# A change to a kernel

A Trainium2 kernel in Tile. Each change is traced through the code before it is run; then its result is given, and at the end why.

## The inputs

The reference program's inputs, by name, type and shape:

~~~text
x: float32 [16, 128, 1024]
ctx_4096: float32 [16, 128, 1024]
L0_xattn_Wq: float32 [1024, 1024]
L0_xattn_bq: float32 [1024]
L0_xattn_Wk: float32 [1024, 256]
L0_xattn_bk: float32 [256]
L0_xattn_Wv: float32 [1024, 256]
L0_xattn_bv: float32 [256]
L0_xattn_Wo: float32 [1024, 1024]
L0_xattn_bo: float32 [1024]
L0_ffn_kernel: bool [1024, 1024]
L0_ffn_scale: float32 []
~~~

## The kernel

This version passes the check below.

~~~python
import math
from contextlib import ExitStack
import concourse.bass as bass
import concourse.tile as tile
from concourse import mybir
from concourse.masks import make_identity
from concourse._compat import with_exitstack
FP = mybir.dt.float32
FR = mybir.dt.float32r
U8 = mybir.dt.uint8
AF = mybir.ActivationFunctionType
ALU = mybir.AluOpType
AX = mybir.AxisListType
PSUM = bass.MemoryType.PSUM
P = 128
EPS = 1e-5
FRACTION_EXC = 0.8
class Stream:
    def __init__(self):
        self.queue, self.events, self.now, self.n = [], [], 0.0, 0
    def add(self, *gens):
        self.queue.extend(gens)
    def later(self, us, fn):
        self.n += 1
        self.events.append((self.now + us, self.n, fn))
    def due(self):
        while self.events and min(self.events)[0] <= self.now:
            event = min(self.events)
            self.events.remove(event)
            self.now += event[2]() or 0.0
    def drain(self):
        while self.queue:
            self.due()
            try:
                self.now += next(self.queue[0])
            except StopIteration:
                self.queue.pop(0)
        while self.events:
            event = min(self.events)
            self.events.remove(event)
            self.now += event[2]() or 0.0
def mixed(dense, light):
    for us in dense:
        yield us
        yield next(light, 0.0)
    yield from light
@with_exitstack
def kernel_body(
    ctx: ExitStack,
    tc: tile.TileContext,
    x: bass.AP,
    key_value: bass.AP,
    Wq: bass.AP,
    bq: bass.AP,
    Wk: bass.AP,
    bk: bass.AP,
    Wv: bass.AP,
    bv: bass.AP,
    Wo: bass.AP,
    bo: bass.AP,
    ffn_w: bass.AP,
    ffn_scale: bass.AP,
    out: bass.AP,
):
    nc = tc.nc
    B, S, D = x.shape
    KV = Wk.shape[1]
    F = ffn_w.shape[1]
    HD = 32
    NG = D // KV
    NI = P // HD
    NA = KV // P
    NC = D // P
    GB = 2
    T = GB * S
    HALF = 512
    assert S == P and F == D and NG == NI and NC == NA * NG
    n_exc = round(D * FRACTION_EXC)
    w_inh = -FRACTION_EXC / (1.0 - FRACTION_EXC)
    scale = 1.0 / math.sqrt(HD)
    const = ctx.enter_context(tc.tile_pool(name="const", bufs=1))
    work = ctx.enter_context(tc.tile_pool(name="work", bufs=1))
    small = ctx.enter_context(tc.tile_pool(name="small", bufs=4))
    ps_mm = ctx.enter_context(tc.tile_pool(name="ps_mm", bufs=2, space=PSUM))
    ps_tp = ctx.enter_context(tc.tile_pool(name="ps_tp", bufs=2, space=PSUM))
    ps_sc = ctx.enter_context(tc.tile_pool(name="ps_sc", bufs=4, space=PSUM))
    ident = const.tile([P, P], FP, name="ident")
    make_identity(nc, ident)
    minus_half = const.tile([P, 1], FP, name="minus_half")
    nc.gpsimd.memset(minus_half, -0.5)
    wk_sb = const.tile([P, NC, KV], FP, name="wk_sb")
    wv_sb = const.tile([P, NC, KV], FP, name="wv_sb")
    wq_sb = const.tile([P, NA, NC, HALF], FP, name="wq_sb")
    wo_sb = const.tile([P, NA, NG, D], FP, name="wo_sb")
    wf_sb = const.tile([P, NC, F], FR, name="wf_sb")
    bqT = const.tile([P, NA, NG], FP, name="bqT")
    bkT = const.tile([P, NA], FP, name="bkT")
    bv_b = const.tile([P, KV], FP, name="bv_b")
    bo_b = const.tile([P, D], FP, name="bo_b")
    fscale = const.tile([P, 1], FP, name="fscale")
    xs, xns, cs = {}, {}, {}
    def load_ctx(b):
        c_t = work.tile([P, D], FP, tag="ctx", name=f"ctx{b}", bufs=2)
        nc.sync.dma_start(out=c_t, in_=key_value[b])
        cs[b] = c_t
    def load_x(b):
        x_t = work.tile([P, D], FP, tag="xn", name=f"xn{b}", bufs=2)
        nc.sync.dma_start(out=x_t, in_=x[b])
        xns[b] = x_t
    def load_residual(b):
        x_t = work.tile([P, D], FP, tag="x", name=f"x{b}", bufs=3)
        nc.sync.dma_start(out=x_t, in_=x[b])
        nc.gpsimd.tensor_add(x_t, x_t, bo_b)
        xs[b] = x_t
    load_ctx(0)
    nc.sync.dma_start(out=wk_sb, in_=Wk.rearrange("(c p) n -> p c n", p=P))
    load_ctx(1)
    nc.sync.dma_start(out=wv_sb, in_=Wv.rearrange("(c p) n -> p c n", p=P))
    load_x(0)
    load_x(1)
    nc.gpsimd.dma_start(out=bkT, in_=bk)
    nc.gpsimd.dma_start(out=bv_b, in_=bv.partition_broadcast(P))
    nc.gpsimd.dma_start(out=bqT, in_=bq.rearrange("p (a g) -> p a g", a=NA))
    nc.gpsimd.dma_start(out=bo_b, in_=bo.partition_broadcast(P))
    nc.gpsimd.dma_start(out=fscale, in_=ffn_scale.partition_broadcast(P))
    bqs = const.tile([P, NA, NG], FP, name="bqs")
    for a in range(NA):
        nc.sync.dma_start(
            out=wq_sb[:, a],
            in_=Wq.rearrange("(c p) n -> p c n", p=P)[:, :, a * HALF : (a + 1) * HALF],
        )
    for a in range(NA):
        nc.sync.dma_start(
            out=wo_sb[:, a], in_=Wo.rearrange("(a g p) n -> p a g n", g=NG, p=P)[:, a]
        )
    raws = []
    def load_ffn():
        fw = ffn_w.rearrange("(c p) n -> p c n", p=P)
        for h in range(2):
            raw = work.tile([P, NC // 2, F], U8, tag="x", name=f"raw{h}", bufs=3)
            nc.sync.dma_start(out=raw, in_=fw[:, h * NC // 2 : (h + 1) * NC // 2])
            raws.append(raw)
    def convert_ffn():
        row_w = const.tile([P, 1], FP, name="row_w")
        nc.gpsimd.memset(row_w, 1.0)
        nc.gpsimd.affine_select(
            out=row_w,
            in_=row_w,
            compare_op=ALU.is_ge,
            fill=w_inh,
            base=n_exc % P - 1,
            pattern=[[0, 1]],
            channel_multiplier=-1,
        )
        for c in range(NC):
            raw = raws[c // (NC // 2)][:, c % (NC // 2)]
            if (c + 1) * P <= n_exc:
                nc.gpsimd.tensor_copy(wf_sb[:, c], raw)
            elif c * P >= n_exc:
                nc.vector.tensor_scalar_mul(wf_sb[:, c], raw, w_inh)
            else:
                nc.vector.tensor_scalar_mul(wf_sb[:, c], raw, row_w)
    def half_stats(stats, src, k):
        nc.vector.bn_stats(stats[:, k], src[:, k * HALF : (k + 1) * HALF])
    def normalize(dst, src, stats, name):
        mv = small.tile([P, 2], FP, tag="mv", name=f"mv_{name}")
        nc.vector.bn_aggr(mv, stats)
        ve = small.tile([P, 1], FP, tag="ve", name=f"ve_{name}")
        nc.vector.tensor_scalar_add(ve, mv[:, 1:2], EPS)
        rstd = small.tile([P, 1], FP, tag="rstd", name=f"rs_{name}")
        nc.gpsimd.tensor_tensor(rstd, ve, minus_half, ALU.pow)
        nc.vector.tensor_scalar(dst, src, mv[:, 0:1], rstd, ALU.subtract, ALU.mult)
    def new_stats(name):
        return small.tile([P, D // HALF, 6], FP, tag="stats", name=f"st_{name}")
    def transpose_to(dst, src, cols, name):
        for h in range(NC // 4):
            tp = ps_tp.tile([P, 4, P], FP, tag="tp", name=f"tp_{name}_{h}")
            for j in range(4):
                c = 4 * h + j
                nc.tensor.transpose(tp[:, j], src[:, c * P : (c + 1) * P], ident)
            if h % 2 == 0:
                nc.scalar.copy(dst[:, 4 * h : 4 * h + 4, cols], tp)
            else:
                nc.vector.tensor_copy(dst[:, 4 * h : 4 * h + 4, cols], tp)
            yield 0.45
    def accumulate(mm, pairs):
        n = len(pairs)
        for k, (lhsT, rhs) in enumerate(pairs):
            nc.tensor.matmul(mm, lhsT=lhsT, rhs=rhs, start=k == 0, stop=k == n - 1)
            if k % 2 == 1 and k < n - 1:
                yield 2 * rhs.shape[-1] / 600
    cTs, xTs, kTs, vs, qTs = {}, {}, {}, {}, {}
    def prep_ctx(grp):
        cT = work.tile([P, NC, T], FP, tag="cT", name=f"cT{grp}", bufs=1)
        cTs[grp] = cT
        for j in range(GB):
            src = cs.pop(grp * GB + j)
            yield from transpose_to(cT, src, slice(j * S, (j + 1) * S), f"c{grp}_{j}")
    def norm_x(b):
        stats = new_stats(f"a{b}")
        for k in range(D // HALF):
            half_stats(stats, xns[b], k)
        normalize(xns[b], xns[b], stats, f"a{b}")
    def prep_x(grp):
        xTs[grp] = work.tile([P, NC, T], FP, tag="xT", name=f"xT{grp}", bufs=1)
        for j in range(GB):
            b = grp * GB + j
            yield from transpose_to(xTs[grp], xns.pop(b), slice(j * S, (j + 1) * S), f"x{b}")
    def prep_k(grp):
        kT = work.tile([P, NA, T], FP, tag="kT", name=f"kT{grp}", bufs=2)
        kTs[grp] = kT
        for a in range(NA):
            mm = ps_mm.tile([P, T], FP, tag="mm", name=f"k_{grp}_{a}")
            yield from accumulate(
                mm, [(wk_sb[:, c, a * P : (a + 1) * P], cTs[grp][:, c]) for c in range(NC)]
            )
            nc.scalar.activation(kT[:, a], mm, AF.Identity, bias=bkT[:, a : a + 1])
            yield 0.85
    def prep_v(grp):
        for j in range(GB):
            b = grp * GB + j
            v = work.tile([P, KV], FP, tag="v", name=f"v{b}", bufs=4)
            mm = ps_mm.tile([P, KV], FP, tag="mm", name=f"v_{b}")
            yield from accumulate(
                mm, [(cTs[grp][:, c, j * S : (j + 1) * S], wv_sb[:, c]) for c in range(NC)]
            )
            nc.vector.tensor_add(v, mm, bv_b)
            vs[b] = v
            yield 0.85
    def prep_q(grp, a):
        qT = work.tile([P, NG, T], FP, tag="qT", name=f"qT{grp}_{a}", bufs=2)
        qTs[grp, a] = qT
        for g in range(NG):
            mm = ps_mm.tile([P, T], FP, tag="mm", name=f"q_{grp}_{a}_{g}")
            yield from accumulate(
                mm, [(wq_sb[:, a, c, g * P : (g + 1) * P], xTs[grp][:, c]) for c in range(NC)]
            )
            if g % 2 == 0:
                nc.scalar.activation(
                    qT[:, g], mm, AF.Identity, bias=bqs[:, a, g : g + 1], scale=scale
                )
            else:
                nc.vector.tensor_scalar(
                    qT[:, g], mm, scale, bqs[:, a, g : g + 1], ALU.mult, ALU.add
                )
            yield 0.85
    yTs = {}
    def scores(b, a):
        grp, cols = b // GB, slice(b % GB * S, (b % GB + 1) * S)
        qT, kT = qTs[grp, a], kTs[grp]
        tiles = [ps_sc.tile([P, NG, S], FP, tag="sc", name=f"sc_{b}_{a}_{i}") for i in range(NI)]
        for g in range(NG):
            for i in range(NI):
                rows = slice(i * HD, (i + 1) * HD)
                nc.tensor.matmul(
                    tiles[i][:, g],
                    lhsT=qT[rows, g, cols],
                    rhs=kT[rows, a, cols],
                    start=True,
                    stop=True,
                )
        return tiles
    def exponentials(b, a, i, tile_):
        n = f"{b}_{a}_{i}"
        negm = small.tile([P, NG], FP, tag="negm", name=f"negm_{n}")
        nc.vector.tensor_reduce(negm, tile_, AX.X, ALU.max, negate=True)
        p = work.tile([P, NG, S], FP, tag="p", name=f"p_{n}", bufs=4)
        total = small.tile([P, NG], FP, tag="total", name=f"total_{n}")
        for g in range(NG):
            nc.scalar.activation(
                p[:, g],
                tile_[:, g],
                AF.Exp,
                bias=negm[:, g : g + 1],
                accum_out=total[:, g : g + 1],
            )
        return p, total
    def divide(b, a, i, p, total):
        inv = small.tile([P, NG], FP, tag="inv", name=f"inv_{b}_{a}_{i}")
        nc.vector.reciprocal(inv, total)
        nc.vector.tensor_mul(p, p, inv.unsqueeze(2).to_broadcast([P, NG, S]))
    def turn(b, a, i, p):
        tp = ps_tp.tile([P, NG, S], FP, tag="tp", name=f"tpp_{b}_{a}_{i}")
        for g in range(NG):
            nc.tensor.transpose(tp[:, g], p[:, g], ident)
        pt = work.tile([P, NG, S], FP, tag="pt", name=f"pt_{b}_{a}_{i}", bufs=4)
        if i % 2 == 0:
            nc.scalar.copy(pt, tp)
        else:
            nc.vector.tensor_copy(pt, tp)
        return pt
    def weighted(b, a, pts):
        mm = ps_mm.tile([P, NG, S], FP, tag="mm", name=f"av_{b}_{a}")
        for i in range(NI):
            h = a * NI + i
            nc.tensor.matmul(
                mm[i * HD : (i + 1) * HD],
                lhsT=vs[b][:, h * HD : (h + 1) * HD],
                rhs=pts[i],
                start=True,
                stop=True,
            )
        if a == 0:
            yTs[b] = work.tile([P, NA, NG, S], FP, tag="yT", name=f"yT{b}", bufs=1)
        nc.vector.tensor_copy(yTs[b][:, a], mm)
    x2Ts, x2ns = {}, {}
    def out_proj(b):
        yT, x_t = yTs.pop(b), xs[b]
        stats = new_stats(f"f{b}")
        for h in range(D // HALF):
            cut = slice(h * HALF, (h + 1) * HALF)
            mm = ps_mm.tile([P, HALF], FP, tag="mm", name=f"o_{b}_{h}")
            yield from accumulate(
                mm, [(yT[:, c // NG, c % NG], wo_sb[:, c // NG, c % NG, cut]) for c in range(NC)]
            )
            nc.vector.tensor_add(x_t[:, cut], mm, x_t[:, cut])
            half_stats(stats, x_t, h)
            yield 1.7
        x2n = work.tile([P, D], FP, tag="xn", name=f"x2n{b}", bufs=2)
        normalize(x2n, x_t, stats, f"f{b}")
        x2ns[b] = x2n
    def ffn_transpose(b):
        hi = work.tile([P, NC, S], FR, tag="x2h", name=f"x2h{b}", bufs=1)
        lo = work.tile([P, NC, S], FR, tag="x2l", name=f"x2l{b}", bufs=1)
        src = x2ns.pop(b)
        x2Ts[b] = (lo, hi)
        for h in range(NC // 4):
            tp = ps_tp.tile([P, 4, P], FP, tag="tp", name=f"tp_f{b}_{h}")
            for j in range(4):
                c = 4 * h + j
                nc.tensor.transpose(tp[:, j], src[:, c * P : (c + 1) * P], ident)
            cut = slice(4 * h, 4 * h + 4)
            nc.scalar.copy(hi[:, cut], tp)
            nc.vector.tensor_tensor(lo[:, cut], tp, hi[:, cut], ALU.subtract)
            yield 0.45
    def ffn(b):
        parts, x_t = x2Ts.pop(b), xs.pop(b)
        for h in range(F // HALF):
            cut = slice(h * HALF, (h + 1) * HALF)
            mm = ps_mm.tile([P, HALF], FP, tag="mm", name=f"f_{b}_{h}")
            pairs = [(part[:, c], wf_sb[:, c, cut]) for c in range(NC) for part in parts]
            for us in accumulate(mm, pairs):
                yield us / 4
            nc.vector.scalar_tensor_tensor(
                x_t[:, cut], mm, fscale, x_t[:, cut], ALU.mult, ALU.add
            )
            yield 0.43
        nc.gpsimd.dma_start(out=out[b], in_=x_t)
    with tc.manual_schedule():
        stream = Stream()
        stream.add(prep_ctx(0), prep_k(0))
        stream.drain()
        nc.vector.tensor_scalar_mul(bqs, bqT, scale)
        for j in range(GB):
            norm_x(j)
        stream.add(prep_v(0), prep_x(0), prep_q(0, 0))
        stream.drain()
        def attend(b, a):
            tiles = scores(b, a)
            stream.now += 1.2
            pts = [None] * NI
            for i in range(NI):
                at = 0.7 + 2.4 * i
                def first(i=i):
                    p, total = exponentials(b, a, i, tiles[i])
                    stream.later(2.3, lambda: divide(b, a, i, p, total))
                    def third():
                        pts[i] = turn(b, a, i, p)
                        return 0.45
                    stream.later(4.0, third)
                stream.later(at, first)
            return pts
        NGRP = B // GB
        order = [(b, a) for b in range(B) for a in range(NA)]
        for s, (b, a) in enumerate(order):
            pts = attend(b, a)
            grp, q = b // GB, b % GB * NA + a
            nxt = grp + 1
            more = nxt < NGRP
            if q == 0:
                light = iter(())
                if more:
                    load_ctx(nxt * GB)
                    load_ctx(nxt * GB + 1)
                    light = prep_ctx(nxt)
                if b == 0:
                    load_ffn()
                    stream.later(12.0, convert_ffn)
                load_residual(b)
                if b > 0:
                    stream.add(mixed(out_proj(b - 1), light), prep_q(grp, 1), ffn_transpose(b - 1))
                else:
                    stream.add(light, prep_q(grp, 1))
            elif q == 1:
                if b > 0:
                    stream.add(ffn(b - 1))
                if more:
                    stream.add(prep_k(nxt))
                    load_x(nxt * GB)
                    load_x(nxt * GB + 1)
                    stream.later(9.0, lambda b=nxt * GB: norm_x(b))
            elif q == 2:
                load_residual(b)
                if more:
                    norm_x(nxt * GB + 1)
                    stream.add(mixed(out_proj(b - 1), prep_x(nxt)), prep_v(nxt))
                else:
                    stream.add(out_proj(b - 1))
                stream.add(ffn_transpose(b - 1))
            else:
                stream.add(ffn(b - 1))
                if more:
                    stream.add(prep_q(nxt, 0))
            stream.drain()
            weighted(b, a, pts)
            stream.now += 1.0
        stream.add(out_proj(B - 1), ffn_transpose(B - 1), ffn(B - 1))
        stream.drain()
_INS = [
    "x",
    "ctx_4096",
    "L0_xattn_Wq",
    "L0_xattn_bq",
    "L0_xattn_Wk",
    "L0_xattn_bk",
    "L0_xattn_Wv",
    "L0_xattn_bv",
    "L0_xattn_Wo",
    "L0_xattn_bo",
    "L0_ffn_kernel",
    "L0_ffn_scale",
]
_OUTS = [((16, 128, 1024), "float32")]
def kernel(**inputs):
    import numpy as _np
    import concourse.bacc as _bacc
    import concourse.tile as _tile
    from concourse import mybir as _mybir
    from concourse.bass_utils import run_bass_kernel_spmd as _run
    nc = _bacc.Bacc("TRN2", target_bir_lowering=False, num_devices=1)
    arrays, args = {}, []
    for name in _INS:
        a = _np.ascontiguousarray(inputs[name])
        if name == "L0_xattn_Wq":
            a = _np.ascontiguousarray(a.reshape(1024, 2, 4, 4, 32).transpose(0, 1, 3, 2, 4)).reshape(1024, 1024)
        elif name == "L0_xattn_bq":
            a = _np.ascontiguousarray(a.reshape(2, 4, 4, 32).transpose(1, 3, 0, 2)).reshape(128, 8)
        elif name == "L0_xattn_bk":
            a = _np.ascontiguousarray(a.reshape(2, 128).transpose(1, 0))
        elif name == "L0_xattn_Wo":
            a = _np.ascontiguousarray(a.reshape(2, 4, 4, 32, 1024).transpose(0, 2, 1, 3, 4)).reshape(1024, 1024)
        arrays[f"in_{name}_dram"] = a
        args.append(nc.dram_tensor(f"in_{name}_dram", a.shape, _mybir.dt.from_np(a.dtype), kind="ExternalInput").ap())
    for i, (shape, dtype) in enumerate(_OUTS):
        dt = _mybir.dt.from_np(_np.dtype(dtype))
        args.append(nc.dram_tensor(f"out_{i}_dram", shape, dt, kind="ExternalOutput").ap())
    with _tile.TileContext(nc) as tc:
        kernel_body(tc, *args)
    r = _run(nc, [arrays], core_ids=[0])
    got = tuple(r.results[0][f"out_{i}_dram"] for i in range(len(_OUTS)))
    return got[0]
~~~

## The check

Each version is built for the chip and then run in the instruction-level simulator with its race detector on. The run must end, and the outputs must be finite and agree with the reference within bounds. A version can fail by a data race, a semaphore race, a deadlock, NaN or inf, wrong values, a read of memory that it has not written, or a refusal by the build. The simulator fills memory that was never written with NaN and refuses most reads of bytes that still belong to an earlier tile. Tile gives a tile its slot at its first write; tiles of one tag take their slots in the order in which the code first writes them, while other ready work may be reordered; a deadlock over slots is found when the kernel is built.

## Change 1, to the kernel above

~~~diff
--- before.py
+++ after.py
@@ -110,8 +110,13 @@
     def load_residual(b):
         x_t = work.tile([P, D], FP, tag="x", name=f"x{b}", bufs=3)
         nc.sync.dma_start(out=x_t, in_=x[b])
-        nc.gpsimd.tensor_add(x_t, x_t, bo_b)
         xs[b] = x_t
+        for k in range(4):
+            cut = slice(k * D // 4, (k + 1) * D // 4)
+            stream.later(
+                6.0 + 4.0 * k,
+                lambda cut=cut: nc.gpsimd.tensor_add(x_t[:, cut], x_t[:, cut], bo_b[:, cut]) and None,
+            )
     load_ctx(0)
     nc.sync.dma_start(out=wk_sb, in_=Wk.rearrange("(c p) n -> p c n", p=P))
     load_ctx(1)
@@ -172,17 +177,6 @@
         nc.vector.tensor_scalar(dst, src, mv[:, 0:1], rstd, ALU.subtract, ALU.mult)
     def new_stats(name):
         return small.tile([P, D // HALF, 6], FP, tag="stats", name=f"st_{name}")
-    def transpose_to(dst, src, cols, name):
-        for h in range(NC // 4):
-            tp = ps_tp.tile([P, 4, P], FP, tag="tp", name=f"tp_{name}_{h}")
-            for j in range(4):
-                c = 4 * h + j
-                nc.tensor.transpose(tp[:, j], src[:, c * P : (c + 1) * P], ident)
-            if h % 2 == 0:
-                nc.scalar.copy(dst[:, 4 * h : 4 * h + 4, cols], tp)
-            else:
-                nc.vector.tensor_copy(dst[:, 4 * h : 4 * h + 4, cols], tp)
-            yield 0.45
     def accumulate(mm, pairs):
         n = len(pairs)
         for k, (lhsT, rhs) in enumerate(pairs):
@@ -190,29 +184,42 @@
             if k % 2 == 1 and k < n - 1:
                 yield 2 * rhs.shape[-1] / 600
     cTs, xTs, kTs, vs, qTs = {}, {}, {}, {}, {}
+    HC = NC // 2
+    def turned(store, srcs, grp, h, name):
+        tT = work.tile([P, HC, T], FP, tag="tT", name=f"{name}T{grp}_{h}", bufs=3)
+        store[grp, h] = tT
+        for j in range(GB):
+            b = grp * GB + j
+            src = srcs.pop(b) if h == 1 else srcs[b]
+            tp = ps_tp.tile([P, HC, P], FP, tag="tp", name=f"tp_{name}{b}_{h}")
+            for c in range(HC):
+                at = (h * HC + c) * P
+                nc.tensor.transpose(tp[:, c], src[:, at : at + P], ident)
+            dst = tT[:, :, j * S : (j + 1) * S]
+            if j == 0:
+                nc.scalar.copy(dst, tp)
+            else:
+                nc.vector.tensor_copy(dst, tp)
+            yield 0.45
     def prep_ctx(grp):
-        cT = work.tile([P, NC, T], FP, tag="cT", name=f"cT{grp}", bufs=1)
-        cTs[grp] = cT
-        for j in range(GB):
-            src = cs.pop(grp * GB + j)
-            yield from transpose_to(cT, src, slice(j * S, (j + 1) * S), f"c{grp}_{j}")
+        for h in range(2):
+            yield from turned(cTs, cs, grp, h, "c")
+    def prep_x(grp, h):
+        yield from turned(xTs, xns, grp, h, "x")
+    def chunk(store, grp, c):
+        return store[grp, c // HC][:, c % HC]
     def norm_x(b):
         stats = new_stats(f"a{b}")
         for k in range(D // HALF):
             half_stats(stats, xns[b], k)
         normalize(xns[b], xns[b], stats, f"a{b}")
-    def prep_x(grp):
-        xTs[grp] = work.tile([P, NC, T], FP, tag="xT", name=f"xT{grp}", bufs=1)
-        for j in range(GB):
-            b = grp * GB + j
-            yield from transpose_to(xTs[grp], xns.pop(b), slice(j * S, (j + 1) * S), f"x{b}")
     def prep_k(grp):
         kT = work.tile([P, NA, T], FP, tag="kT", name=f"kT{grp}", bufs=2)
         kTs[grp] = kT
         for a in range(NA):
             mm = ps_mm.tile([P, T], FP, tag="mm", name=f"k_{grp}_{a}")
             yield from accumulate(
-                mm, [(wk_sb[:, c, a * P : (a + 1) * P], cTs[grp][:, c]) for c in range(NC)]
+                mm, [(wk_sb[:, c, a * P : (a + 1) * P], chunk(cTs, grp, c)) for c in range(NC)]
             )
             nc.scalar.activation(kT[:, a], mm, AF.Identity, bias=bkT[:, a : a + 1])
             yield 0.85
@@ -222,7 +229,7 @@
             v = work.tile([P, KV], FP, tag="v", name=f"v{b}", bufs=4)
             mm = ps_mm.tile([P, KV], FP, tag="mm", name=f"v_{b}")
             yield from accumulate(
-                mm, [(cTs[grp][:, c, j * S : (j + 1) * S], wv_sb[:, c]) for c in range(NC)]
+                mm, [(chunk(cTs, grp, c)[:, j * S : (j + 1) * S], wv_sb[:, c]) for c in range(NC)]
             )
             nc.vector.tensor_add(v, mm, bv_b)
             vs[b] = v
@@ -233,7 +240,7 @@
         for g in range(NG):
             mm = ps_mm.tile([P, T], FP, tag="mm", name=f"q_{grp}_{a}_{g}")
             yield from accumulate(
-                mm, [(wq_sb[:, a, c, g * P : (g + 1) * P], xTs[grp][:, c]) for c in range(NC)]
+                mm, [(wq_sb[:, a, c, g * P : (g + 1) * P], chunk(xTs, grp, c)) for c in range(NC)]
             )
             if g % 2 == 0:
                 nc.scalar.activation(
@@ -301,24 +308,25 @@
                 stop=True,
             )
         if a == 0:
-            yTs[b] = work.tile([P, NA, NG, S], FP, tag="yT", name=f"yT{b}", bufs=1)
+            yTs[b] = work.tile([P, NA, NG, S], FP, tag="yT", name=f"yT{b}", bufs=2)
         nc.vector.tensor_copy(yTs[b][:, a], mm)
-    x2Ts, x2ns = {}, {}
-    def out_proj(b):
-        yT, x_t = yTs.pop(b), xs[b]
-        stats = new_stats(f"f{b}")
-        for h in range(D // HALF):
-            cut = slice(h * HALF, (h + 1) * HALF)
-            mm = ps_mm.tile([P, HALF], FP, tag="mm", name=f"o_{b}_{h}")
-            yield from accumulate(
-                mm, [(yT[:, c // NG, c % NG], wo_sb[:, c // NG, c % NG, cut]) for c in range(NC)]
-            )
-            nc.vector.tensor_add(x_t[:, cut], mm, x_t[:, cut])
-            half_stats(stats, x_t, h)
-            yield 1.7
-        x2n = work.tile([P, D], FP, tag="xn", name=f"x2n{b}", bufs=2)
-        normalize(x2n, x_t, stats, f"f{b}")
-        x2ns[b] = x2n
+    x2Ts, x2ns, x2stats = {}, {}, {}
+    def out_proj(b, h):
+        yT, x_t = yTs[b], xs[b]
+        if h == 0:
+            x2stats[b] = new_stats(f"f{b}")
+        cut = slice(h * HALF, (h + 1) * HALF)
+        mm = ps_mm.tile([P, HALF], FP, tag="mm", name=f"o_{b}_{h}")
+        yield from accumulate(
+            mm, [(yT[:, c // NG, c % NG], wo_sb[:, c // NG, c % NG, cut]) for c in range(NC)]
+        )
+        nc.vector.tensor_add(x_t[:, cut], mm, x_t[:, cut])
+        stream.later(1.0, lambda: half_stats(x2stats[b], x_t, h) and None)
+        if h == 1:
+            x2n = work.tile([P, D], FP, tag="xn", name=f"x2n{b}", bufs=2)
+            x2ns[b] = x2n
+            stream.later(2.5, lambda: normalize(x2n, x_t, x2stats.pop(b), f"f{b}"))
+        yield 1.7
     def ffn_transpose(b):
         hi = work.tile([P, NC, S], FR, tag="x2h", name=f"x2h{b}", bufs=1)
         lo = work.tile([P, NC, S], FR, tag="x2l", name=f"x2l{b}", bufs=1)
@@ -346,6 +354,21 @@
             )
             yield 0.43
         nc.gpsimd.dma_start(out=out[b], in_=x_t)
+    def attend(b, a, length):
+        tiles = scores(b, a)
+        stream.now += 1.2
+        pts = [None] * NI
+        for i in range(NI):
+            def first(i=i):
+                p, total = exponentials(b, a, i, tiles[i])
+                stream.later(2.3, lambda: divide(b, a, i, p, total))
+                def third():
+                    pts[i] = turn(b, a, i, p)
+                    return 0.45
+                stream.later(length / 2 - 3.0, third)
+            stream.later(0.7 + 2.4 * i, first)
+        return pts
+    nothing = iter(())
     with tc.manual_schedule():
         stream = Stream()
         stream.add(prep_ctx(0), prep_k(0))
@@ -353,68 +376,72 @@
         nc.vector.tensor_scalar_mul(bqs, bqT, scale)
         for j in range(GB):
             norm_x(j)
-        stream.add(prep_v(0), prep_x(0), prep_q(0, 0))
+        stream.add(prep_v(0), prep_x(0, 0), prep_x(0, 1), prep_q(0, 0))
         stream.drain()
-        def attend(b, a):
-            tiles = scores(b, a)
-            stream.now += 1.2
-            pts = [None] * NI
-            for i in range(NI):
-                at = 0.7 + 2.4 * i
-                def first(i=i):
-                    p, total = exponentials(b, a, i, tiles[i])
-                    stream.later(2.3, lambda: divide(b, a, i, p, total))
-                    def third():
-                        pts[i] = turn(b, a, i, p)
-                        return 0.45
-                    stream.later(4.0, third)
-                stream.later(at, first)
-            return pts
         NGRP = B // GB
-        order = [(b, a) for b in range(B) for a in range(NA)]
-        for s, (b, a) in enumerate(order):
-            pts = attend(b, a)
-            grp, q = b // GB, b % GB * NA + a
-            nxt = grp + 1
-            more = nxt < NGRP
-            if q == 0:
-                light = iter(())
-                if more:
-                    load_ctx(nxt * GB)
-                    load_ctx(nxt * GB + 1)
-                    light = prep_ctx(nxt)
-                if b == 0:
-                    load_ffn()
-                    stream.later(12.0, convert_ffn)
-                load_residual(b)
-                if b > 0:
-                    stream.add(mixed(out_proj(b - 1), light), prep_q(grp, 1), ffn_transpose(b - 1))
+        for grp in range(NGRP):
+            b0, b1, nxt = grp * GB, grp * GB + 1, grp + 1
+            p0, p1 = b0 - 2, b0 - 1
+            first, more = grp == 0, nxt < NGRP
+            for q in range(2 * NA):
+                b, a = grp * GB + q % GB, q // GB
+                pts = attend(b, a, 22.0 if more else 15.0)
+                if q == 0:
+                    if first:
+                        load_ffn()
+                        stream.later(12.0, convert_ffn)
+                        stream.add(prep_q(grp, 1))
+                    else:
+                        stream.add(out_proj(p0, 1), out_proj(p1, 0))
+                        stream.add(mixed(out_proj(p1, 1), ffn_transpose(p0)) if more else nothing)
+                    if more:
+                        load_ctx(nxt * GB)
+                        load_ctx(nxt * GB + 1)
+                elif q == 1:
+                    if first:
+                        stream.add(prep_ctx(nxt), prep_k(nxt))
+                    elif more:
+                        stream.add(prep_q(grp, 1), mixed(ffn(p0), prep_ctx(nxt)))
+                    else:
+                        stream.add(mixed(prep_q(grp, 1), ffn_transpose(p0)))
+                    load_residual(b0)
+                elif q == 2:
+                    if more:
+                        load_x(nxt * GB)
+                        load_x(nxt * GB + 1)
+                        stream.later(9.0, lambda: norm_x(nxt * GB))
+                        stream.later(15.0, lambda: norm_x(nxt * GB + 1))
+                        if first:
+                            stream.add(prep_v(nxt))
+                        else:
+                            stream.add(
+                                mixed(prep_k(nxt), ffn_transpose(p1)), prep_v(nxt), ffn(p1)
+                            )
+                    else:
+                        stream.add(ffn(p0), out_proj(p1, 1))
+                    if more:
+                        load_residual(b1)
+                elif more:
+                    stream.add(
+                        prep_x(nxt, 0),
+                        mixed(out_proj(b0, 0), prep_x(nxt, 1)),
+                        prep_q(nxt, 0),
+                    )
                 else:
-                    stream.add(light, prep_q(grp, 1))
-            elif q == 1:
-                if b > 0:
-                    stream.add(ffn(b - 1))
-                if more:
-                    stream.add(prep_k(nxt))
-                    load_x(nxt * GB)
-                    load_x(nxt * GB + 1)
-                    stream.later(9.0, lambda b=nxt * GB: norm_x(b))
-            elif q == 2:
-                load_residual(b)
-                if more:
-                    norm_x(nxt * GB + 1)
-                    stream.add(mixed(out_proj(b - 1), prep_x(nxt)), prep_v(nxt))
-                else:
-                    stream.add(out_proj(b - 1))
-                stream.add(ffn_transpose(b - 1))
-            else:
-                stream.add(ffn(b - 1))
-                if more:
-                    stream.add(prep_q(nxt, 0))
-            stream.drain()
-            weighted(b, a, pts)
-            stream.now += 1.0
-        stream.add(out_proj(B - 1), ffn_transpose(B - 1), ffn(B - 1))
+                    load_residual(b1)
+                    stream.add(
+                        mixed(out_proj(b0, 0), ffn_transpose(p1)), out_proj(b0, 1), ffn(p1)
+                    )
+                stream.drain()
+                weighted(b, a, pts)
+                stream.now += 1.0
+        stream.add(
+            out_proj(b1, 0),
+            mixed(out_proj(b1, 1), ffn_transpose(b0)),
+            ffn(b0),
+            ffn_transpose(b1),
+            ffn(b1),
+        )
         stream.drain()
 _INS = [
     "x",
~~~

### Trace

1. The diff, in order.
- `load_residual`: one GpSimd add becomes four quarter adds, queued at 6, 10, 14 and 18 µs; tag `x`, 3 slots.
- `transpose_to` is removed. `turned` writes half tiles `[P, 4, 256]` of tag `tT`, 3 slots, through PSUM tag `tp`; `chunk` maps c to (half, c % 4). `prep_k`, `prep_v` and `prep_q` read through it.
- `yT` goes from 1 slot to 2.
- `out_proj(b, h)` does one half. Statistics sit in `x2stats`; statistics and normalisation become events.
- `attend` gains `length`, which delays the turn.
- The main loop is reordered to (b0,0), (b1,0), (b0,1), (b1,1), with a separate plan for the last group.

2. Space and constants. B=16, D=1024, NC=8, HC=4, T=256, NA=2. Old `cT` plus `xT` was 16 KiB per partition; three `tT` tiles of 4×256×4 = 4 KiB make 12 KiB. `yT` goes from 4 to 8 KiB. The sum is unchanged. A `tp` tile is 4×128×4 = 2 KiB, one bank, as before.

3. Does `chunk` find what `turned` stored? `store[grp, h] = tT` covers chunks h*4..h*4+3, since `at = (h * HC + c) * P`. Chunk 5 is half 1, index 1. The source is popped only at h == 1. Both column halves j=0,1 are written. Indices agree.

4. `tT`, three slots. Start: c0_0, c0_1, x0_0; then x0_1 needs c0_0, last read by `prep_v(0)`, which precedes it in `stream.add(prep_v(0), prep_x(0, 0), ...)`. Group 0 q1: c1_0 takes c0_1's slot; c1_1 takes that of x0_0, done after `prep_q(0,1)` in q0. q3: x1_0 takes x0_1's slot, x1_1 takes c1_0's after `prep_v(1)` in q2. A middle group: `prep_q(grp, 1)` stands before `mixed(ffn(p0), prep_ctx(nxt))`, so the old x halves are released first. Closed.

5. Tag `x`, three slots. raw0 and raw1 are converted in q0 of group 0; x0 arrives in q1, x1 in q2. In group 1 x2 comes in q1 (free slot) and x3 in q2, after `ffn(0)` in q1. In the last group x14 arrives in q1 while x12 and x13 live, and x15 in q3 after `ffn(12)` in q2. The quarter adds drain in the step that loads the tile; x14's first `out_proj` is in q3 and x15's in the tail. `lambda cut=cut` binds each slice, and `x_t` is local to the call. Operands are SBUF, legal for GpSimd.

6. Are statistics ready before use? `half_stats` fires at +1.0 and `normalize` at +2.5, while `ffn_transpose(p0)` starts only after `out_proj(p1, 0)`, 6.8 µs of yields. The h=0 half is always added earlier, and its event is due before the h=1 normalisation. `x2stats.pop(b)` occurs last. `half_stats` returns None, so `and None` is harmless.

7. Tag `xn`, two slots. Group 1: x2n0 and x2n1 in q0. In q2 `load_x(4)` takes x2n0's slot, released in q0; `load_x(5)` needs that of x2n1, whose readers are in `mixed(prep_k(nxt), ffn_transpose(p1))`, written after the load. Is that a cycle? The load waits on the sync queue. The transposes need x2n1 (ready), x2h (released by `ffn(0)` in q1) and `tp`. The only compute in q2 needing `load_x(5)` is `norm_x(5)` at 15 µs, emitted after the transposes, which finish early in `prep_k`'s 6.8 µs. Later sync work is `load_residual(b1)`, not needed by them. No cycle.

8. Other tags. `v` has 4: v2,v3 are written in q2 while v0,v1 live. `kT` 2: kT of the previous group is finished. `qT` 2: `prep_q(nxt,0)` in q3 follows scores of (b1,0) in q1. `p`, `pt` 4 per step; the turn at +8.0 or +4.5 follows the divide at +2.3. `ctx` is released in q1 before the next q0. Closed.

9. `yT`, two slots, in a middle group: yT(b0) is first written at the end of q0 by `nc.vector.tensor_copy(yTs[b][:, a], mm)`. By then `out_proj(p0, 1)` has read yT(p0). yT(b1) is first written at the end of q1; `out_proj(p1, 1)` ran in q0 under `if more`. Two are live; closed there.

10. The same in the last group, grp=7, p0=12, p1=13, b0=14, b1=15. q0: `out_proj(p0, 1), out_proj(p1, 0)`, then `nothing`, so yT13 still has a reader to come. End of q0: yT14 takes yT12's slot. q1 has only `mixed(prep_q(grp, 1), ffn_transpose(p0))`. End of q1: `weighted(15, 0)` first writes yT15. yT13 is held until `stream.add(ffn(p0), out_proj(p1, 1))` in q2, and yT14 to the tail's predecessor, q3. Three live tiles, two slots: the VectorE copy into yT15 must wait for work written after it.

11. Can that work proceed past the waiting copy? In q2 PE runs `scores(14,1)`, `ffn(12)`, then `out_proj(13,1)`. `av_15_0` keeps one of two `mm` banks, as its only reader is the waiting copy. `f_12_0` takes the other. `f_12_1` needs a bank; f_12_0 is released by VectorE's `scalar_tensor_tensor`, written after the copy. VectorE is an in-order queue (the Trainium skill calls it strict FIFO), so with the written order kept it never reaches that instruction. Chain: copy → yT13's release → `out_proj(13,1)` → PE past `f_12_1` → `scalar_tensor_tensor` → behind the copy. The q2 `tensor_reduce` for the scores is stuck likewise. This is a cycle.

12. Could reordering escape it? If the builder moved later ready VectorE work ahead of the copy, one `mm` bank would suffice and yT13 would be released. The block stands under `tc.manual_schedule()`, whose name speaks for the written order; its rule is not printed. That is the remaining doubt.

13. Weighing: operands, indices, values and space close. The one fault is the last group's third live `yT`, because `out_proj(p1, 1)` moved to q2 while `weighted(b1, 0)` stays in q1. It would be met at build time as a slot deadlock. The forecast is a deadlock.

Verdict before the run: it deadlocks (chance of passing: 20 in 100).

### Result

The version deadlocked.

~~~text
DeadlockException: Deadlock detected!
Tile x15_6049 (needed by I-6050, InstDMACopy from kernel.py::112) is waiting for a slot of tag 'x' of pool 'work' (bufs=3); all of that tag's slots are held by x12_4993, x13_5206, x14_5733.
Tile yT15_5873 (needed by I-5874, InstTensorCopy from kernel.py::312) is waiting for a slot of tag 'yT' of pool 'work' (bufs=2); all of that tag's slots are held by yT13_5180, yT14_5711.
Tile f_12_1_5932 (needed by I-5933, InstMatmult from kernel.py::183) is waiting for a slot of tag 'mm' of pool 'ps_mm' (bufs=2); all of that tag's slots are held by av_15_0_5868, f_12_0_5895.
If the tiles on a line above must be live at the same time, raise bufs= for their tag or give some of them another tag.
  line 484, in kernel: with _tile.TileContext(nc) as tc:
~~~

## Trying a fix

Steps 10 and 11 found this: yT15_5873 waits on yT13_5180 and yT14_5711, and f_12_1_5932 on av_15_0_5868 and f_12_0_5895. The x15_6049 line follows, since x12_4993 needs `ffn(p0)`. `out_proj(p1, 1)` belongs in q1; a third `yT` slot costs scarce SBUF.

~~~diff
--- before.py
+++ after.py
@@ -404,5 +404,5 @@
                         stream.add(prep_q(grp, 1), mixed(ffn(p0), prep_ctx(nxt)))
                     else:
-                        stream.add(mixed(prep_q(grp, 1), ffn_transpose(p0)))
+                        stream.add(mixed(prep_q(grp, 1), ffn_transpose(p0)), out_proj(p1, 1))
                     load_residual(b0)
                 elif q == 2:
@@ -419,5 +419,5 @@
                             )
                     else:
-                        stream.add(ffn(p0), out_proj(p1, 1))
+                        stream.add(ffn(p0))
                     if more:
                         load_residual(b1)
~~~

The q1 drain emits `out_proj(13, 1)` before `weighted(15, 0)`, so yT13's last reader precedes yT15's first write and two slots suffice. x2n13 lives until q3 beside x2n12, filling both `xn` slots; x2n14 comes after x2n12's transposes. Space is unchanged. `ffn(12)` in q2 then frees x12 for x15. A hidden fault later in the last group or in the simulator remains possible, but none shows in the code. Chance of passing: 88 in 100.

The patched version passed the check.

The patched version passed, which confirms that running `out_proj(p1, 1)` in q1 ends the build's deadlock; it was not run on a chip. The patch cures the fault. The try wrongly set x2n13 beside x2n12: the transposes that last read x2n12 are written before x2n13's first write, so the two need not be live together, and two `xn` slots are enough. The patch gives up one part of the change's plan for the last group: that half projection no longer shares q2 with `ffn(p0)`. Queuing `out_proj(p1, 1)` in place of `nothing` in q0 would be another place to mend; no run tested that.

## Why change 1 failed

The rule that decides the case is that a slot stays taken until the old tile's last access; the holders listed in the message show it, and the code gives the slot counts. That VectorE keeps the written order around the waiting copy remains likely, as the message names no such pair of instructions. Before change 1, `out_proj(b - 1)` ran ahead of the next first write to the single `yT` slot.

On a chip. The build stops while the instructions are being ordered, so no program exists and nothing reaches a chip.

The trace in hindsight. Steps 10 and 11 decided it, and both hold; the patched version bears them out.

Recounted: a `yT` slot is 2 × 4 × 128 × 4 bytes, 4 KiB per partition; one `out_proj` half yields 3 × 1.707 + 1.7, about 6.8 µs; `ffn` reaches f_12_1 about 3.4 µs in, before the first turn, which is due no earlier than 5.2 µs.

Step 12 left open whether later VectorE work could pass the copy; the first result shows that this build found no such escape. Step 5 placed x15 after `ffn(12)`, which fits the x line as a consequence: the slot count of `x` is unchanged in the patched version, and it passed.

To carry over. When a schedule moves a tile's last reader to a later step, even in only one group, count the live tiles of its tag at each first write there, then check whether the late reader depends on work behind the waiting write, as it does here through a PSUM slot.
